# A change to a kernel

A Trainium2 kernel in raw Bass for eight cores. Each change is traced through the code before it is run; then its result is given, and at the end why.

## The inputs

From the reference program:

~~~python
kernel_name = 'mk_dlrm_tower_d1_rec_r8_3e640b'
~~~

The reference program's inputs, by name, type and shape, before any split over the cores:

~~~text
dense_ctx: float32 [2048, 16]
ids: int32 [2048, 32]
tbl_0: float32 [1250, 64]
tbl_1: float32 [1250, 64]
tbl_2: float32 [1000, 64]
tbl_3: float32 [12500, 64]
tbl_4: float32 [125000, 64]
tbl_5: float32 [1250, 64]
tbl_6: float32 [1000, 64]
tbl_7: float32 [1250, 64]
tbl_8: float32 [1250, 64]
tbl_9: float32 [125000, 64]
tbl_10: float32 [1000, 64]
tbl_11: float32 [12500, 64]
tbl_12: float32 [1000, 64]
tbl_13: float32 [1000, 64]
tbl_14: float32 [125000, 64]
tbl_15: float32 [1000, 64]
tbl_16: float32 [1000, 64]
tbl_17: float32 [12500, 64]
tbl_18: float32 [1250, 64]
tbl_19: float32 [1000, 64]
tbl_20: float32 [12500, 64]
tbl_21: float32 [1000, 64]
tbl_22: float32 [1250, 64]
tbl_23: float32 [1000, 64]
tbl_24: float32 [1000, 64]
tbl_25: float32 [1000, 64]
tbl_26: float32 [1250, 64]
tbl_27: float32 [1250, 64]
tbl_28: float32 [12500, 64]
tbl_29: float32 [12500, 64]
tbl_30: float32 [1000, 64]
tbl_31: float32 [1000, 64]
W_top1: float32 [512, 512]
b_top1: float32 [512]
W_top2: float32 [512, 256]
b_top2: float32 [256]
W_top3: float32 [256, 1]
L0_rec_kernel: float32 [64, 496, 64]
~~~

## The kernel

This version passes the check below.

~~~python
from contextlib import ExitStack
import numpy as np
import concourse.bass as bass
from concourse import mybir
F32 = mybir.dt.float32
I32 = mybir.dt.int32
U32 = mybir.dt.uint32
ALU = mybir.AluOpType
ACT = mybir.ActivationFunctionType
CORES = 8
BATCH, FIELDS, DIM, DENSE = 2048, 32, 64, 16
H1, H2 = 512, 256
N = BATCH // CORES
SUBS = N // 128
PAIRS = FIELDS * (FIELDS - 1) // 2
PHASES = FIELDS // 2
Z_BLOCKS = (PAIRS + DENSE) // 128
Z_BANKS = Z_BLOCKS // 2
H1_BLOCKS, H2_BLOCKS = H1 // 128, H2 // 128
T_SLOTS = 2
PROD_SLOTS = 8
LOOKUP_FIELDS = {0: (2, 6), 2: (10, 12), 4: (13, 15), 6: (16, 19)}
LOOKUP_PHASES = list(LOOKUP_FIELDS)
LOOKUP_ROWS, LOOKUP_CHUNKS = 1000, 8
LOOKUP_PARTITIONS = LOOKUP_ROWS // LOOKUP_CHUNKS
ORDER = [f for f in range(FIELDS) if all(f not in pair for pair in LOOKUP_FIELDS.values())]
for phase, pair in LOOKUP_FIELDS.items():
    ORDER[2 * phase:2 * phase] = pair
def pair_row(r, c):
    r, c = sorted((ORDER[r], ORDER[c]))
    return r * (FIELDS - 1) - r * (r - 1) // 2 + c - r - 1
def units_in_order():
    units = []
    for m in range(1, PHASES):
        left = list(range(m))
        if len(units) % 2:
            units.append((m, left.pop(min(1, m - 1))))
        if len(left) % 2:
            left = left[1:] + left[:1] if left[0] == 0 else left
        units += [(m, k) for k in left]
    return units
UNITS = units_in_order()
TAILS = PHASES // 2
K_COLS = len(UNITS) * 2 * DIM
def unit_col(m, k):
    return (m * (m - 1) // 2 + k) * 2 * DIM
def tail_col(t):
    return K_COLS + t * DIM
def plan():
    items = [(b[0], (a, b), None) for a, b in zip(UNITS[::2], UNITS[1::2])]
    half = max(i for i, item in enumerate(items) if item[0] <= PHASES // 2 - 1) + 1
    items.insert(half, (PHASES // 2 - 1, None, 0))
    items.append((PHASES - 1, None, 1))
    z_rows = [None] * (Z_BLOCKS * 128)
    for i, (_, units, group) in enumerate(items):
        bank, place = divmod(i // 2, 16)
        for q in range(4):
            row = 128 * (2 * bank + i % 2) + 32 * q + 2 * place
            if units is None:
                t = 4 * group + q
                z_rows[row] = pair_row(4 * t, 4 * t + 1)
                z_rows[row + 1] = pair_row(4 * t + 2, 4 * t + 3)
            else:
                m, k = units[q % 2]
                c = 2 * m + q // 2
                z_rows[row] = pair_row(2 * k, c)
                z_rows[row + 1] = pair_row(2 * k + 1, c)
    for j in range(2):
        for q in range(4):
            for e in range(2):
                z_rows[128 * (2 + j) + 32 * q + 30 + e] = PAIRS + 8 * j + 2 * q + e
    assert sorted(z_rows) == list(range(PAIRS + DENSE))
    return items, z_rows
HALVES = (slice(0, 64), slice(64, 128))
ITEM_LIST, Z_ROWS = plan()
ITEMS = len(ITEM_LIST)
FIRST_ITEM = [min(i for i, x in enumerate(ITEM_LIST) if x[0] >= m) for m in range(PHASES)]
POOL_ITEMS = [46, 50, 54]
H_AT = 50
def transpose_before(item):
    return [p for p in range(1, PHASES)
            if max(0, FIRST_ITEM[p] - (0 if p < 5 else 1 if p < 7 else 3 if p < 11 else 6)) == item]
def one_hots_before(item):
    chunks = [(n, j) for n in (2, 3) for j in range(LOOKUP_CHUNKS)]
    return chunks[4:][2 * item - 2:2 * item] if item else chunks[:4]
def by_vector(i):
    return i + 1 - sum(j <= i for j in POOL_ITEMS)
def wait_multiplied(engine, i, vector_sem, pool_sem):
    if i in POOL_ITEMS:
        engine.wait_ge(pool_sem, POOL_ITEMS.index(i) + 1)
    else:
        engine.wait_ge(vector_sem, by_vector(i))
def dlrm_tower(nc, ids, lookup_ids, lookup_rows, tables, k_phases, k_tails, w1, b1, w2, b2, w3, dense,
               sel_in, ident_in, y_out):
    ctx = ExitStack()
    with ctx:
        def sb(name, shape, dt=F32):
            return ctx.enter_context(nc.sbuf_tensor(name, shape, dt))
        def psum(name, shape):
            return ctx.enter_context(nc.psum_tensor(name, shape, F32))
        def sem(name):
            return ctx.enter_context(nc.semaphore(name))
        k_sb = sb("k_sb", [128, K_COLS + TAILS * DIM])
        idx = sb("idx", [128, PHASES * 2 * SUBS], I32)
        wanted = sb("wanted", [LOOKUP_PARTITIONS, len(LOOKUP_PHASES), 2, N], I32)
        row_of = sb("row_of", [LOOKUP_PARTITIONS, LOOKUP_CHUNKS])
        stage = sb("stage", [128, PHASES, SUBS, 2, DIM])
        looked_in = sb("looked_in", [LOOKUP_PARTITIONS, len(LOOKUP_PHASES), 2, LOOKUP_CHUNKS, DIM])
        e_t = sb("e_t", [128, PHASES, N])
        e_tail = sb("e_tail", [128, TAILS, N])
        prod = sb("prod", [128, PROD_SLOTS // 2, 4, 2, N])
        one_hot = [prod[0:LOOKUP_PARTITIONS, 2 * n:2 * n + 2].rearrange("p a q j n -> p (a q j) n").rearrange(
            "p (c f) n -> p c f n", f=2) for n in range(2)]
        one_hot += [k_sb[0:LOOKUP_PARTITIONS, unit_col(m, 0):unit_col(m, 0) + LOOKUP_CHUNKS * 2 * N].rearrange(
            "p (c f n) -> p c f n", c=LOOKUP_CHUNKS, f=2) for m in (13, 10)]
        t_sb = sb("t_sb", [128, 4, N])
        w1_sb = sb("w1_sb", [128, Z_BLOCKS, H1])
        w2_sb = sb("w2_sb", [128, H1_BLOCKS, H2])
        w3_sb = sb("w3_sb", [128, H2_BLOCKS])
        b1_sb = sb("b1_sb", [128, H1_BLOCKS])
        b2_sb = sb("b2_sb", [128, H2_BLOCKS])
        z_sb = sb("z_sb", [128, Z_BLOCKS, N])
        dense_sb = sb("dense_sb", [128, 2, N])
        h1_sb = sb("h1_sb", [128, H1_BLOCKS, N])
        h2_sb = sb("h2_sb", [128, H2_BLOCKS, N])
        y_sb = sb("y_sb", [1, N])
        sel = sb("sel", [128, 62])
        ident = sb("ident", [128, 128])
        t_ps = psum("t_ps", [128, T_SLOTS, 4, N])
        z_ps = psum("z_ps", [128, Z_BANKS, 2, N])
        e_ps = psum("e_ps", [128, 2, N])
        h1_ps = psum("h1_ps", [128, 2, N])
        ident_loaded = sem("ident_loaded")
        sel_loaded = sem("sel_loaded")
        idx_loaded = sem("idx_loaded")
        wanted_loaded = [sem(f"wanted_loaded{h}") for h in range(2)]
        lookups_loaded = [sem(f"lookups_loaded{p}") for p in LOOKUP_PHASES]
        one_hot_ready = sem("one_hot_ready")
        k_loaded = [sem(f"k_loaded{m}") for m in range(PHASES)]
        dense_zeroed = sem("dense_zeroed")
        dense_loaded = sem("dense_loaded")
        mlp_weights_loaded = sem("mlp_weights_loaded")
        gathered = [sem(f"gathered{p}") for p in range(PHASES)]
        transposed = sem("transposed")
        e_t_ready = sem("e_t_ready")
        e_tail_ready = sem("e_tail_ready")
        items_formed = sem("items_formed")
        items_multiplied = sem("items_multiplied")
        items_copied = sem("items_copied")
        pool_multiplied = sem("pool_multiplied")
        items_summed = sem("items_summed")
        z_stored = sem("z_stored")
        h1_formed = sem("h1_formed")
        h1_stored = sem("h1_stored")
        h2_formed = sem("h2_formed")
        h2_stored = sem("h2_stored")
        y_formed = sem("y_formed")
        y_stored = sem("y_stored")
        y_written = sem("y_written")
        def e_out(p):
            return (e_ps, h1_ps)[p % 2][:, 0, :]
        def prod_slot(i):
            return prod[:, i // 2 % (PROD_SLOTS // 2), :, i % 2, :]
        def by_pairs(chunks):
            return chunks.rearrange("p (a b) n -> p a b n", b=2)
        def rows_of(i):
            _, units, group = ITEM_LIST[i]
            if units is None:
                return by_pairs(e_tail[:, 4 * group:4 * group + 4, :])
            first, second = units[0][1], units[1][1]
            return e_t[:, first:second + 1:second - first, :].unsqueeze(1).to_broadcast([128, 2, 2, N])
        block = ctx.enter_context(nc.Block())
        @block.gpsimd
        def _(pool):
            nc.gpsimd.memset(dense_sb[:], 0.0).then_inc(dense_zeroed, 1)
            pool.wait_ge(idx_loaded, 16)
            for p in range(PHASES):
                if p in LOOKUP_PHASES:
                    continue
                for field in range(2):
                    for sub in range(SUBS):
                        column = (p * 2 + field) * SUBS + sub
                        pool.indirect_dma_start(
                            stage[:, p, sub, field, :], None, tables[2 * p + field],
                            bass.IndirectOffsetOnAxis(
                                ap=idx[:, column:column + 1].bitcast(U32), axis=0),
                        ).then_inc(gathered[p], 16)
                    if p > 1:
                        pool.wait_ge(gathered[p], (field + 1) * SUBS * 16)
            for n, i in enumerate(POOL_ITEMS):
                pool.wait_ge(items_summed, i // 2 * 2 - PROD_SLOTS + 2)
                pool.wait_ge(items_copied, n + 1)
                nc.gpsimd.tensor_tensor(
                    by_pairs(prod_slot(i)), by_pairs(t_sb[:]), rows_of(i), ALU.mult
                ).then_inc(pool_multiplied, 1)
        @block.sync
        def _(sp):
            def load_tables(n):
                for field in range(2):
                    sp.dma_start(looked_in[:, n, field], tables[2 * LOOKUP_PHASES[n] + field].rearrange(
                        "(p j) d -> p j d", j=LOOKUP_CHUNKS)).then_inc(lookups_loaded[n], 16)
            def load_k(m):
                sp.dma_start(k_sb[:, unit_col(m, 0):unit_col(m, m)], k_phases[m]
                             ).then_inc(k_loaded[m], 16)
            def load_wanted(h):
                sp.dma_start(wanted[:, 2 * h:2 * h + 2].rearrange("p l f n -> p (l f) n"),
                             lookup_ids[4 * h:4 * h + 4].unsqueeze(0).to_broadcast(
                                 [LOOKUP_PARTITIONS, 4, N])).then_inc(wanted_loaded[h], 16)
            sp.dma_start(idx[:], ids).then_inc(idx_loaded, 16)
            sp.dma_start(row_of[:], lookup_rows).then_inc(wanted_loaded[0], 16)
            load_wanted(0)
            load_tables(0)
            sp.dma_start(ident[:], ident_in).then_inc(ident_loaded, 16)
            load_tables(1)
            for m in range(1, 4):
                load_k(m)
            load_wanted(1)
            load_tables(2)
            load_k(4)
            sp.dma_start(sel[:], sel_in).then_inc(sel_loaded, 16)
            load_tables(3)
            for m in range(5, 7):
                load_k(m)
            sp.wait_ge(dense_zeroed, 1)
            for q in range(4):
                sp.dma_start(dense_sb[32 * q + 30:32 * q + 32], dense[q]).then_inc(dense_loaded, 16)
            for m in range(7, PHASES):
                sp.wait_ge(e_t_ready, m - 3)
                load_k(m)
                if m == 7:
                    sp.dma_start(k_sb[:, K_COLS:], k_tails).then_inc(k_loaded[0], 16)
            for to, source in ((w1_sb, w1), (w2_sb, w2), (w3_sb, w3), (b1_sb, b1), (b2_sb, b2)):
                sp.dma_start(to[:], source).then_inc(mlp_weights_loaded, 16)
        @block.tensor
        def _(pe):
            def transpose_phase(p):
                if p > 1:
                    pe.wait_ge(e_tail_ready, p - 1)
                if p in LOOKUP_PHASES:
                    look_up(p)
                    return
                pe.wait_ge(gathered[p], 2 * SUBS * 16)
                for sub in range(SUBS):
                    last = nc.tensor.transpose(e_out(p)[:, sub * 128:(sub + 1) * 128],
                                               stage[:, p, sub].rearrange("p f d -> p (f d)"), ident[:])
                last.then_inc(transposed, 1)
            def look_up(p):
                n = LOOKUP_PHASES.index(p)
                pe.wait_ge(lookups_loaded[n], 2 * 16)
                for j in range(LOOKUP_CHUNKS):
                    pe.wait_ge(one_hot_ready, n * LOOKUP_CHUNKS + j + 1)
                    for field, here in enumerate(HALVES):
                        last = nc.tensor.matmul(e_out(p)[here], looked_in[:, n, field, j],
                                                one_hot[n][:, j, field],
                                                start=j == 0, stop=j == LOOKUP_CHUNKS - 1)
                last.then_inc(transposed, 1)
            def form(i):
                phase, units, group = ITEM_LIST[i]
                slot = i % T_SLOTS
                pe.wait_ge(e_t_ready, phase + 1)
                if i >= T_SLOTS:
                    wait_multiplied(pe, i - T_SLOTS, items_multiplied, items_copied)
                if units is None:
                    pe.wait_ge(k_loaded[0], 16)
                    for q in range(4):
                        t = 4 * group + q
                        col = tail_col(t)
                        for odd, here in enumerate(HALVES):
                            rows, m = HALVES[1 - odd], 2 * t + odd
                            last = nc.tensor.matmul(t_ps[here, slot, q, :], k_sb[rows, col:col + DIM],
                                                    e_t[rows, m, :], start=q % 2 == 0, stop=q % 2 == 1)
                else:
                    for m in sorted({m for m, _ in units}):
                        pe.wait_ge(k_loaded[m], 16)
                    for b, (m, k) in enumerate(units):
                        col = unit_col(m, k)
                        for a, rows in enumerate(HALVES):
                            last = nc.tensor.matmul(t_ps[:, slot, 2 * a + b, :],
                                                    k_sb[rows, col:col + 2 * DIM], e_t[rows, m, :],
                                                    start=b == 0, stop=b == 1)
                last.then_inc(items_formed, 1)
            def sum_two(i):
                if i == 0:
                    pe.wait_ge(sel_loaded, 16)
                bank, place = divmod(i // 2, 16)
                selector = sel[:, 30 - 2 * place:62 - 2 * place]
                two = prod[:, i // 2 % (PROD_SLOTS // 2)]
                for j in range(2):
                    wait_multiplied(pe, i + j, items_multiplied, pool_multiplied)
                for q in range(4):
                    last = nc.tensor.matmul(z_ps[32 * q:32 * q + 32, bank], selector, two[:, q],
                                            start=place == 0, stop=place == 15 or i == ITEMS - 2)
                last.then_inc(items_summed, 2)
            def h1_out(n):
                return (h1_ps, e_ps)[n // 2][:, n % 2, :]
            def h1_step(n, b, starts):
                return nc.tensor.matmul(h1_out(n), w1_sb[:, b, n * 128:(n + 1) * 128], z_sb[:, b, :],
                                        start=starts and b == 0 and n % 2 == 0,
                                        stop=b == Z_BLOCKS - 1 and n % 2 == 1)
            def h1_first_half():
                pe.wait_ge(mlp_weights_loaded, 5 * 16)
                pe.wait_ge(z_stored, 2)
                pe.wait_ge(e_tail_ready, PHASES)
                for n in range(H1_BLOCKS):
                    for b in range(Z_BLOCKS // 2):
                        h1_step(n, b, True)
            def mlp_end():
                for b in range(Z_BLOCKS // 2, Z_BLOCKS):
                    pe.wait_ge(z_stored, b + 1)
                    for n in range(H1_BLOCKS):
                        last = h1_step(n, b, False)
                        if b == Z_BLOCKS - 1 and n % 2:
                            last.then_inc(h1_formed, 2)
                for b in range(H1_BLOCKS):
                    pe.wait_ge(h1_stored, b + 1)
                    for j in range(H2_BLOCKS):
                        last = nc.tensor.matmul(t_ps[:, 0, 2 * j, :], w2_sb[:, b, j * 128:(j + 1) * 128],
                                                h1_sb[:, b, :], start=b == 0, stop=b == H1_BLOCKS - 1)
                        if b == H1_BLOCKS - 1:
                            last.then_inc(h2_formed, 1)
                for j in range(H2_BLOCKS):
                    pe.wait_ge(h2_stored, j + 1)
                    last = nc.tensor.matmul(t_ps[0:1, 1, 0, :], w3_sb[:, j:j + 1], h2_sb[:, j, :],
                                            start=j == 0, stop=j == H2_BLOCKS - 1)
                last.then_inc(y_formed, 1)
            look_up(0)
            pe.wait_ge(ident_loaded, 16)
            for i in range(ITEMS):
                for p in transpose_before(i):
                    transpose_phase(p)
                if i == H_AT:
                    h1_first_half()
                form(i)
                if i % 2 and i > 1:
                    sum_two(i - 3)
            sum_two(ITEMS - 2)
            mlp_end()
        @block.vector
        def _(dve):
            def multiply(i):
                if i >= PROD_SLOTS:
                    dve.wait_ge(items_summed, i // 2 * 2 - PROD_SLOTS + 2)
                if ITEM_LIST[i][1] is None:
                    dve.wait_ge(e_tail_ready, ITEM_LIST[i][0] + 1)
                else:
                    dve.wait_ge(e_t_ready, ITEM_LIST[i][0] + 1)
                dve.wait_ge(items_formed, i + 1)
                nc.vector.tensor_tensor(
                    by_pairs(prod_slot(i)), by_pairs(t_ps[:, i % T_SLOTS]), rows_of(i), ALU.mult
                ).then_inc(items_multiplied, 1)
            def one_hot_chunk(n, j):
                for field in range(2):
                    last = nc.vector.tensor_scalar(one_hot[n][:, j, field], wanted[:, n, field],
                                                   row_of[:, j:j + 1], None, ALU.is_equal)
                last.then_inc(one_hot_ready, 1)
            dve.wait_ge(wanted_loaded[0], 2 * 16)
            for n in range(2):
                for j in range(LOOKUP_CHUNKS):
                    one_hot_chunk(n, j)
            dve.wait_ge(wanted_loaded[1], 16)
            for i in range(ITEMS):
                for n, j in one_hots_before(i):
                    one_hot_chunk(n, j)
                if i not in POOL_ITEMS:
                    multiply(i)
            dve.wait_ge(dense_loaded, 4 * 16)
            dve.wait_ge(items_summed, ITEMS)
            for j in range(2):
                nc.vector.tensor_tensor(z_sb[:, 2 + j, :], z_ps[:, 1, j, :], dense_sb[:, j, :], ALU.add
                                        ).then_inc(z_stored, 1)
        @block.scalar
        def _(act):
            def copy_phase(p):
                act.wait_ge(transposed, p + 1)
                nc.scalar.copy(e_t[:, p, :], e_out(p)).then_inc(e_t_ready, 1)
                here = HALVES[p % 2]
                nc.scalar.copy(e_tail[here, p // 2, :], e_out(p)[here]).then_inc(e_tail_ready, 1)
            def copy_item(i):
                n = POOL_ITEMS.index(i)
                act.wait_ge(items_formed, i + 1)
                if n > 0:
                    act.wait_ge(pool_multiplied, n)
                nc.scalar.copy(t_sb[:], t_ps[:, i % T_SLOTS]).then_inc(items_copied, 1)
            def store_first_bank():
                act.wait_ge(items_summed, 32)
                for j in range(2):
                    nc.scalar.copy(z_sb[:, j, :], z_ps[:, 0, j]).then_inc(z_stored, 1)
            def relu(to, source, bias):
                return nc.scalar.activation(to, source, ACT.Relu, bias=bias)
            copy_phase(0)
            for i in range(ITEMS):
                for p in transpose_before(i):
                    copy_phase(p)
                if i in POOL_ITEMS:
                    copy_item(i)
                if i == 35:
                    store_first_bank()
            for n in range(H1_BLOCKS):
                act.wait_ge(h1_formed, n + 1)
                relu(h1_sb[:, n, :], (h1_ps, e_ps)[n // 2][:, n % 2, :], b1_sb[:, n:n + 1]
                     ).then_inc(h1_stored, 1)
            for j in range(H2_BLOCKS):
                act.wait_ge(h2_formed, j + 1)
                relu(h2_sb[:, j, :], t_ps[:, 0, 2 * j, :], b2_sb[:, j:j + 1]).then_inc(h2_stored, 1)
            act.wait_ge(y_formed, 1)
            nc.scalar.copy(y_sb[:], t_ps[0:1, 1, 0, :]).then_inc(y_stored, 1)
            act.wait_ge(y_stored, 1)
            act.dma_start(y_out, y_sb[:]).then_inc(y_written, 16)
            act.wait_ge(y_written, 16)
def kernel(**inputs):
    from concourse.bass_utils import run_bass_kernel_spmd
    nc = bass.Bass("TRN2", target_bir_lowering=False)
    repeated, per_core = {}, {}
    def declare(name, shape, dtype):
        return nc.dram_tensor(name, shape, mybir.dt.from_np(dtype), kind="ExternalInput").ap()
    def give(name, array):
        repeated[name] = np.ascontiguousarray(array)
        return declare(name, array.shape, array.dtype)
    def give_split(name, array):
        per_core[name] = np.ascontiguousarray(array)
        return declare(name, array.shape[1:], array.dtype)
    ordered = np.asarray(inputs["ids"])[:, ORDER]
    ids = ordered.reshape(CORES, SUBS, 128, FIELDS)
    ids = give_split("ids_in", ids.transpose(0, 2, 3, 1).reshape(CORES, 128, FIELDS * SUBS))
    wanted = ordered[:, [2 * p + field for p in LOOKUP_PHASES for field in range(2)]]
    wanted = give_split("lookup_ids_in", wanted.reshape(CORES, N, -1).transpose(0, 2, 1))
    rows = np.arange(LOOKUP_ROWS, dtype=np.float32).reshape(LOOKUP_PARTITIONS, LOOKUP_CHUNKS)
    rows = give("lookup_rows_in", rows)
    dense = np.asarray(inputs["dense_ctx"]).reshape(CORES, N, 2, 4, 2)
    dense = give_split("dense_in", dense.transpose(0, 3, 4, 2, 1))
    tables = [give(f"table_{f}", np.asarray(inputs[f"tbl_{f}"])) for f in ORDER]
    k = np.asarray(inputs["L0_rec_kernel"])
    def weights(r, c):
        pair = k[:, pair_row(r, c), :]
        return pair if ORDER[r] < ORDER[c] else pair.T
    k_phases = [None]
    for m in range(1, PHASES):
        halves = [np.concatenate([weights(r, c) for r in range(2 * m)], axis=1) for c in (2 * m, 2 * m + 1)]
        k_phases.append(give(f"k{m}_in", np.concatenate(halves)))
    k_tails = give("k_tails_in", np.concatenate(
        [np.concatenate([weights(4 * t + 3, 4 * t + 2) for t in range(TAILS)], axis=1),
         np.concatenate([weights(4 * t, 4 * t + 1) for t in range(TAILS)], axis=1)]))
    w1 = give("w1_in", np.asarray(inputs["W_top1"])[Z_ROWS].reshape(Z_BLOCKS, 128, H1).transpose(1, 0, 2))
    b1 = give("b1_in", np.asarray(inputs["b_top1"]).reshape(H1_BLOCKS, 128).T)
    w2 = give("w2_in", np.asarray(inputs["W_top2"]).reshape(H1_BLOCKS, 128, H2).transpose(1, 0, 2))
    b2 = give("b2_in", np.asarray(inputs["b_top2"]).reshape(H2_BLOCKS, 128).T)
    w3 = give("w3_in", np.asarray(inputs["W_top3"]).reshape(H2_BLOCKS, 128).T)
    sel = np.zeros((128, 62), np.float32)
    sel[0:64, 30] = 1.0
    sel[64:128, 31] = 1.0
    sel = give("sel_in", sel)
    ident = give("ident_in", np.eye(128, dtype=np.float32))
    y = nc.dram_tensor("y_out", (1, N), F32, kind="ExternalOutput").ap()
    dlrm_tower(nc, ids, wanted, rows, tables, k_phases, k_tails, w1, b1, w2, b2, w3, dense, sel, ident, y)
    in_maps = [{**repeated, **{name: a[core] for name, a in per_core.items()}} for core in range(CORES)]
    result = run_bass_kernel_spmd(nc, in_maps, core_ids=list(range(CORES)))
    return np.concatenate([result.results[core]["y_out"].reshape(N, 1) for core in range(CORES)])
~~~

## The check

Each version is built for the chip and then run in the instruction-level simulator with its race detector on. The run must end, and the outputs must be finite and agree with the reference within bounds. A version can fail by a data race, a semaphore race, a deadlock, NaN or inf, wrong values, a read of memory that it has not written, or a refusal by the build. The simulator fills memory that was never written with NaN and refuses most reads of bytes that still belong to an earlier tile.

## Change 1, to the kernel above

~~~diff
--- before.py
+++ after.py
@@ -75,14 +75,16 @@
 ITEM_LIST, Z_ROWS = plan()
 ITEMS = len(ITEM_LIST)
 FIRST_ITEM = [min(i for i, x in enumerate(ITEM_LIST) if x[0] >= m) for m in range(PHASES)]
-POOL_ITEMS = [46, 50, 54]
-H_AT = 50
+POOL_ITEMS = [50, 54, 58]
+H_AT = 54
 def transpose_before(item):
     return [p for p in range(1, PHASES)
-            if max(0, FIRST_ITEM[p] - (0 if p < 5 else 1 if p < 7 else 3 if p < 11 else 6)) == item]
+            if max(0, FIRST_ITEM[p] - (0 if p < 5 else 1 if p < 8 else 2)) == item]
 def one_hots_before(item):
     chunks = [(n, j) for n in (2, 3) for j in range(LOOKUP_CHUNKS)]
     return chunks[4:][2 * item - 2:2 * item] if item else chunks[:4]
+def gather_after(p, field):
+    return 4 + (2 * (p - 8) + field) * 11 // 4
 def by_vector(i):
     return i + 1 - sum(j <= i for j in POOL_ITEMS)
 def wait_multiplied(engine, i, vector_sem, pool_sem):
@@ -133,7 +135,8 @@
         ident_loaded = sem("ident_loaded")
         sel_loaded = sem("sel_loaded")
         idx_loaded = sem("idx_loaded")
-        wanted_loaded = [sem(f"wanted_loaded{h}") for h in range(2)]
+        rows_loaded = sem("rows_loaded")
+        wanted_loaded = [sem(f"wanted_loaded{p}") for p in LOOKUP_PHASES]
         lookups_loaded = [sem(f"lookups_loaded{p}") for p in LOOKUP_PHASES]
         one_hot_ready = sem("one_hot_ready")
         k_loaded = [sem(f"k_loaded{m}") for m in range(PHASES)]
@@ -169,6 +172,13 @@
                 return by_pairs(e_tail[:, 4 * group:4 * group + 4, :])
             first, second = units[0][1], units[1][1]
             return e_t[:, first:second + 1:second - first, :].unsqueeze(1).to_broadcast([128, 2, 2, N])
+        def load_wanted(engine, n):
+            engine.dma_start(wanted[:, n], lookup_ids[2 * n:2 * n + 2].unsqueeze(0).to_broadcast(
+                [LOOKUP_PARTITIONS, 2, N])).then_inc(wanted_loaded[n], 16)
+        def load_tables(engine, n):
+            for field in range(2):
+                engine.dma_start(looked_in[:, n, field], tables[2 * LOOKUP_PHASES[n] + field].rearrange(
+                    "(p j) d -> p j d", j=LOOKUP_CHUNKS)).then_inc(lookups_loaded[n], 16)
         block = ctx.enter_context(nc.Block())
         @block.gpsimd
         def _(pool):
@@ -178,6 +188,10 @@
                 if p in LOOKUP_PHASES:
                     continue
                 for field in range(2):
+                    if p >= 8:
+                        pool.wait_ge(items_formed, gather_after(p, field))
+                    elif p >= 5:
+                        pool.wait_ge(e_t_ready, p - 3 + field)
                     for sub in range(SUBS):
                         column = (p * 2 + field) * SUBS + sub
                         pool.indirect_dma_start(
@@ -185,8 +199,6 @@
                             bass.IndirectOffsetOnAxis(
                                 ap=idx[:, column:column + 1].bitcast(U32), axis=0),
                         ).then_inc(gathered[p], 16)
-                    if p > 1:
-                        pool.wait_ge(gathered[p], (field + 1) * SUBS * 16)
             for n, i in enumerate(POOL_ITEMS):
                 pool.wait_ge(items_summed, i // 2 * 2 - PROD_SLOTS + 2)
                 pool.wait_ge(items_copied, n + 1)
@@ -195,30 +207,22 @@
                 ).then_inc(pool_multiplied, 1)
         @block.sync
         def _(sp):
-            def load_tables(n):
-                for field in range(2):
-                    sp.dma_start(looked_in[:, n, field], tables[2 * LOOKUP_PHASES[n] + field].rearrange(
-                        "(p j) d -> p j d", j=LOOKUP_CHUNKS)).then_inc(lookups_loaded[n], 16)
             def load_k(m):
                 sp.dma_start(k_sb[:, unit_col(m, 0):unit_col(m, m)], k_phases[m]
                              ).then_inc(k_loaded[m], 16)
-            def load_wanted(h):
-                sp.dma_start(wanted[:, 2 * h:2 * h + 2].rearrange("p l f n -> p (l f) n"),
-                             lookup_ids[4 * h:4 * h + 4].unsqueeze(0).to_broadcast(
-                                 [LOOKUP_PARTITIONS, 4, N])).then_inc(wanted_loaded[h], 16)
             sp.dma_start(idx[:], ids).then_inc(idx_loaded, 16)
-            sp.dma_start(row_of[:], lookup_rows).then_inc(wanted_loaded[0], 16)
-            load_wanted(0)
-            load_tables(0)
+            sp.dma_start(row_of[:], lookup_rows).then_inc(rows_loaded, 16)
+            load_wanted(sp, 0)
+            load_wanted(sp, 1)
             sp.dma_start(ident[:], ident_in).then_inc(ident_loaded, 16)
-            load_tables(1)
             for m in range(1, 4):
                 load_k(m)
-            load_wanted(1)
-            load_tables(2)
+            load_wanted(sp, 2)
+            load_tables(sp, 2)
             load_k(4)
             sp.dma_start(sel[:], sel_in).then_inc(sel_loaded, 16)
-            load_tables(3)
+            load_wanted(sp, 3)
+            load_tables(sp, 3)
             for m in range(5, 7):
                 load_k(m)
             sp.wait_ge(dense_zeroed, 1)
@@ -353,11 +357,13 @@
                     last = nc.vector.tensor_scalar(one_hot[n][:, j, field], wanted[:, n, field],
                                                    row_of[:, j:j + 1], None, ALU.is_equal)
                 last.then_inc(one_hot_ready, 1)
-            dve.wait_ge(wanted_loaded[0], 2 * 16)
+            dve.wait_ge(rows_loaded, 16)
             for n in range(2):
+                dve.wait_ge(wanted_loaded[n], 16)
                 for j in range(LOOKUP_CHUNKS):
                     one_hot_chunk(n, j)
-            dve.wait_ge(wanted_loaded[1], 16)
+            for n in range(2, 4):
+                dve.wait_ge(wanted_loaded[n], 16)
             for i in range(ITEMS):
                 for n, j in one_hots_before(i):
                     one_hot_chunk(n, j)
@@ -387,6 +393,10 @@
                     nc.scalar.copy(z_sb[:, j, :], z_ps[:, 0, j]).then_inc(z_stored, 1)
             def relu(to, source, bias):
                 return nc.scalar.activation(to, source, ACT.Relu, bias=bias)
+            load_tables(act, 0)
+            load_tables(act, 1)
+            act.wait_ge(rows_loaded, 16)
+            nc.scalar.copy(y_sb[:, 0:1], row_of[0:1, 0:1])
             copy_phase(0)
             for i in range(ITEMS):
                 for p in transpose_before(i):
~~~

### Trace

**Step 1, hunks.**
- `POOL_ITEMS` becomes [50, 54, 58] and `H_AT` 54. `transpose_before` gets new lead distances, and `gather_after` is new.
- `wanted_loaded` grows to four semaphores, and `rows_loaded` is added for `row_of`.
- `load_wanted` and `load_tables` become shared functions taking an engine; `wanted[:, n]` is loaded per lookup.
- Pool gathers wait on `items_formed` or `e_t_ready`. The `gathered` waits on Pool are removed.
- Sync queue: order of DMAs into `wanted`, `looked_in`, `row_of`; tables 0 and 1 leave it.
- Vector: waits on `rows_loaded` and `wanted_loaded[n]`.
- Scalar: issues tables 0 and 1, waits for `rows_loaded`, and copies one element into `y_sb`.

**Step 2, the schedule numbers.** There are 120 units, giving 60 items, plus tails at index 14 and index 61, so `ITEMS` = 62. `FIRST_ITEM` for p = 1..15 is 0, 0, 1, 3, 5, 7, 10, 15, 19, 23, 28, 34, 40, 46, 53. The new formula places transposes at items 0, 0, 1, 3, 4, 6, 9, 13, 17, 21, 26, 32, 38, 44, 51. The order is monotone, and every phase comes at or before its first use. The scalar loop calls the same function, so its `copy_phase` order matches `transposed`.

**Step 3, can a gather wait form a cycle?** The non-lookup phases are 1, 3, 5, 7 and 8 to 15.
- p=1 and p=3 have no wait. p=5 waits `e_t_ready` 2 and 3, that is phases 1 and 2 copied; its transpose is at item 4. p=7 waits 4 and 5, phase 4 being copied from item 3; its transpose is at item 9.
- `gather_after` gives p8: 4, 6; p9: 9, 12; p10: 15, 17; p11: 20, 23; p12: 26, 28; p13: 31, 34; p14: 37, 39; p15: 42, 45.
- Before transpose p, PE has formed 13, 17, 21, 26, 32, 38, 44 and 51 items for p8 to p15. Each exceeds the larger threshold (6, 12, 17, 23, 28, 34, 39, 45).

Pool therefore never waits for an item that sits behind its own gather.

**Step 4, do the removed `gathered` waits leave data unordered?** The reader is PE: `pe.wait_ge(gathered[p], 2 * SUBS * 16)` is 64, exactly four DMAs of 16 on a semaphore used only for that phase. No intermediate value is used now. The `stage[:, p, sub, field, :]` slices are disjoint, so no destination is reused. Is the descriptor carveout overrun? Before p9's second field, 12 formed items imply phase 7 was transposed. At most about ten gathers of 128 rows are pending near p9's first field, roughly 1300 descriptor pairs of 16 bytes a side, about 20 KiB against a 16-partition ring of 16 KiB per partition. It stays small.

**Step 5, one-hot buffers.** `one_hots_before` gives lookup 2 its eighth chunk before multiply 2, and lookup 3 before multiply 6. PE looks up phase 4 at item 3 and phase 6 at item 6. Vector needs `items_formed` 2 and 6 respectively for the multiplies ahead of those chunks, and both are already issued. The alias of `prod` with one-hots 0 and 1: multiply(0) waits `e_t_ready` 3, so lookups of phases 0 and 2 have finished. The alias in `k_sb`: one-hot 3 occupies columns 5760..9856, phases 10 to 12, and `load_k(10)` waits `e_t_ready` 7, phase 6 copied. One-hot 2 begins at 9984, and `load_k(13)` waits 10. Early `load_k` calls up to 6 end at column 2688. Nothing overlaps live data.

**Step 6, new loads.** `wanted[:, n]` is [125, 2, N]; the source rows `lookup_ids[2n:2n+2]` broadcast to [125, 2, N], and the host lays rows out lookup-major, then field. Vector waits `rows_loaded` 16, `wanted_loaded[0]` and [1] before their chunks, and [2] and [3] before the item loop. Each of these semaphores has one DMA. `lookups_loaded[n]` still gets two increments of 16, and PE waits 32. The Sync DMAs for lookups 2 and 3 precede its first wait, so no cycle arises. Scalar issues tables 0 and 1 before any wait. DMA from the scalar queue is ordinary HWDGE.

**Step 7, the added scalar copy.** `nc.scalar.copy(y_sb[:, 0:1], row_of[0:1, 0:1])` reads bytes that `rows_loaded` covers, and operands are one partition of SBUF, fp32. It has no increment, and `y_sb` is written again at the end. Is that write-after-write unordered? The next scalar instruction, the `e_t` copy, carries `e_t_ready`; the Trainium skill's PSUM page states that the ScalarE queue is strict FIFO. PE waits on that, and the final copy waits `y_formed` from PE, far downstream. The order holds, and the final copy overwrites the element with the answer.

**Step 8, Pool items.** All three are even, so they use `t_ps` slot 0.
- Item 50: units of phase 14. Scalar waits `items_formed` 51, copies, and PE's form(52) waits `items_copied` 1. Pool waits `items_summed` 44, set by sum_two(42) at item 45; that pair used the same product pair slot (21 % 4 = 25 % 4 = 1).
- Item 54: the scalar copy also waits `pool_multiplied` 1, which guards `t_sb`. Pool waits 48.
- Item 58: Pool waits 52, supplied at PE item 53. form(60) waits `items_copied` 3; sum_two(58) at item 61 waits `pool_multiplied` 3.

`by_vector(51)` is 51 and `by_vector(61)` is 59, matching Vector's 59 multiplies. `rows_of` steps stay positive: phase 14 has left order 2..13, 0, and item 53 pairs (14,0) with (15,1), step 1. `e_t` visibility for Pool comes through `items_copied`, raised by the scalar copy that waited `items_formed`, after PE waited `e_t_ready` 15 or 16.

**Step 9, scalar order against PE.** Scalar does phase 14 at 44, copy 50, phase 15 at 51, then copy 54. PE's transpose 15 comes after form(50), so scalar is not held. form(53) needs `e_t_ready` 16, available from item 51. `store_first_bank` at 35 waits 32 sums, reached at PE item 33, before PE needs phase 13's copy. z bank 1 is what PE writes afterwards (sum_two(32)), so scalar reads of bank 0 meet no writer.

**Step 10, PSUM banks at `H_AT`.** h1 output goes to `h1_ps` and `e_ps`. The last transpose (item 51) precedes item 54, and `pe.wait_ge(e_tail_ready, PHASES)` waits for all scalar reads. `transpose_phase(p)` waits `e_tail_ready` p-1, so the same-bank phase p-2 has been read. `z_stored` 2 comes from item 35. MLP weights follow `load_k(15)`, which waits `e_t_ready` 12, met well before. The tail at 14 waits `e_t_ready` 8, and phase 7 is transposed at 9.

**Step 11, weighing.** No cycle, stale read or bank overlap was met. The riskiest new access is the set of gathers without a Pool-side completion wait. It is closed by `pe.wait_ge(gathered[p], 2 * SUBS * 16)`, and the thresholds of step 3 keep the pacing free of a cycle. The second is the early `y_sb` write, closed by the FIFO chain of step 7. The forecast is that the version passes.

Verdict before the run: it passes the check (chance of passing: 90 in 100).

### Result

The version passed the check.

## Why change 1 passed

A near version deadlocked:

~~~text
DeadlockException: Deadlock detected!
simulate(): machine quiescent with 5 timeline(s) still parked — deadlock:
  Core 0: ACT waits for PE, PE waits for ACT.
  Core 0: ACT is stuck at I-1406 (EventSemaphore, just before kernel.py:389): items_formed (Sem151) is 50 and must be >= 51. PE I-892 (Matmult, kernel.py:282) would add 1, but comes 15 instructions after I-877, where PE is stuck; 11 more instructions would add to it.
  Core 0: PE is stuck at I-877 (EventSemaphore, just before kernel.py:301): e_tail_ready (Sem150) is 15 and must be >= 16. ACT I-1410 (TensorCopy, kernel.py:383) would add 1, but comes 4 instructions after I-1406, where ACT is stuck.
[cut]
~~~

From that version to this one:

~~~diff
--- before.py
+++ after.py
@@ -77,5 +77,5 @@
 FIRST_ITEM = [min(i for i, x in enumerate(ITEM_LIST) if x[0] >= m) for m in range(PHASES)]
 POOL_ITEMS = [50, 54, 58]
-H_AT = 50
+H_AT = 54
 def transpose_before(item):
     return [p for p in range(1, PHASES)
~~~

The place that could break most easily is the spot where `h1_first_half` enters the PE order. It waits `pe.wait_ge(e_tail_ready, PHASES)`, 16, so phase 15 must be transposed by PE and copied by ACT first. The new lead distance of 2 puts both at item 51, since `FIRST_ITEM[15]` is 53. With `H_AT = 54` PE has passed `transpose_phase(15)` and `form(50)` by then. ACT can finish `copy_item(50)`, which waits `items_formed` 51, and then run `copy_phase(15)`.

The near version kept `H_AT = 50`. The message shows both ends of the cycle. PE is stuck with `e_tail_ready` 15 of 16, ahead of `form(50)`. ACT is stuck with `items_formed` 50 of 51, and its own phase 15 copy (I-1410) comes 4 instructions behind I-1406. The transpose of phase 15 also stood behind PE's wait, at item 51.

The kernel before the change could use `H_AT = 50`, because its lead of 6 put phase 15 at item 47 and its first Pool items were 46 and 50.

The rule comes from the code and the message: a wait must not precede, in its own engine's order, an instruction that its count depends on. Behaviour on the chip is not run.

The trace in hindsight. The forecast was right. Steps 9 and 10 decided it: step 9 has "PE's transpose 15 comes after form(50), so scalar is not held", and step 10 puts item 51 before item 54. They do not say that 50 would have closed a cycle. Recounted, the transposes, the gather thresholds, the alias columns 5760 to 9856 and the 59 Vector multiplies all agree. The result settles the pacing of the gathers and the early `y_sb` write for the simulator only. Step 4's estimate of about 20 KiB of pending descriptors and its "It stays small" rest on counting one descriptor pair for each gathered row and on the size of the ring, which no run on a chip tests here.

To carry over. When transpose lead distances or the items that ScalarE copies for Pool are moved, recheck every early-placed block that waits for all phases: the last phase's transpose on PE, and each ScalarE wait ahead of its copy, must be satisfiable by PE instructions before that block.
